# Transformer layer: cross attention, self attention, shared and top-two routed experts

A Trainium2 kernel in raw Bass, and a series of changes to it. Each change is traced through the code, then its result is given.

The kernel keeps 512 tokens in `xs` as four tiles of 128 partitions and takes them through cross attention over 1601 context rows, self attention, and a feed-forward with two shared and eight routed experts. Five engine programs run in one block. The step items listed by `plan()` set the order of the attention, shared-expert and routing work, and the routed experts then go through a ring of four weight buffers. Matrix products gather in eight PSUM banks that later stages reuse, and the scalar and vector engines move the results to SBUF. Semaphores with running counts order the engines, and the `link` helpers on the GpSimd and vector engines make an instruction finish before the next one on that engine reads its result.

## The inputs

The reference program's inputs, by name, type and shape:

~~~text
x: float32 [8, 64, 256]
ctx_1024: float32 [8, 1601, 256]
L0_xattn_Wq: float32 [256, 256]
L0_xattn_bq: float32 [256]
L0_xattn_Wk: float32 [256, 256]
L0_xattn_bk: float32 [256]
L0_xattn_Wv: float32 [256, 256]
L0_xattn_bv: float32 [256]
L0_xattn_Wo: float32 [256, 256]
L0_xattn_bo: float32 [256]
L0_attn_Wq: float32 [256, 256]
L0_attn_bq: float32 [256]
L0_attn_Wk: float32 [256, 256]
L0_attn_bk: float32 [256]
L0_attn_Wv: float32 [256, 256]
L0_attn_bv: float32 [256]
L0_ffn_centroids: float32 [8, 256]
L0_ffn_routing_bias: float32 [8]
L0_ffn_Wfc_r: float32 [8, 1024, 256]
L0_ffn_Wproj_r: float32 [8, 256, 1024]
L0_ffn_Wfc_sh: float32 [2, 1024, 256]
L0_ffn_Wproj_sh: float32 [2, 256, 1024]
~~~

## The kernel

This version passes the check below. Parts that the changes do not touch are left out, as marked.

~~~python
from contextlib import ExitStack
import concourse.bass as bass
from concourse import mybir
ALU = mybir.AluOpType
ACT = mybir.ActivationFunctionType
AX_X = mybir.AxisListType.X
F32 = mybir.dt.float32
F32R = mybir.dt.float32r
U32 = mybir.dt.uint32
P = 128
D = 256
C = D // P
B, SQ, KV = 8, 64, 1601
T = B // 2
N = B * SQ
F = 1024
J = F // P
SHARED, ROUTED, TOP = 2, 8, 2
KT = -(-KV // P)
KREM = KV - (KT - 1) * P
BANK = 512
SCH = -(-KV // BANK)
TG = -(-KT // 4)
STEP_W = C * P + D
EPS = 1e-5
SCALE = 1.0 / 16.0
MASKED = -3.0e38
OVER = (TOP * N - ROUTED) // P
SLOTS = ROUTED + OVER
DIRECT = 2
RING = 4
LEAD = 3
HALF = N // 2
UNITS = 2 * SHARED * J
TAIL = 2
XWQT, XWKT, XWVT, XWO, AWQ, AWK, AWVT = range(7)
XBQ, XBK, XBV, ABQ, ABK, CENT = range(6)
NCOLS = CENT + ROUTED
WARM = 10
def scols(ch):
    return slice(ch * BANK, min(KV, (ch + 1) * BANK))
def plan():
    order = []
    def having(first, *names):
        return [(name, first) for name in names] if first >= 0 else []
    for t in range(T - 1):
        c, late = t - 1, t - 2
        order += [("T", t, 0), *having(late, "probT"), ("T", t, 1), *having(c, "mixT"), ("T", t, 2),
                  *having(late, "z"), ("T", t, 3), *having(c, "proj"), *having(late, "norm3"), *having(c, "norm2")]
        if t == 0:
            order += [("bias_folds", ), ("W", t, 0, 4)]
        order += [("S", t + 1, 0), ("S", t + 1, 1), *having(c, "xn2T"), *having(late, "xn3T", "xl"),
                  ("S", t + 1, 2), *having(c, "tq"), ("S", t + 1, 3), ("exp", t + 1, 0), ("exp", t + 1, 1),
                  *([("W", t, 0, 3)] if t else []), *having(c, "sc", "v", "exp2"),
                  ("exp", t + 1, 2), ("exp", t + 1, 3), ("W", t, 3 if t else 4, KT)]
    t, c, late = T - 1, T - 2, T - 3
    order += [("T", t, 0), ("T", t, 1), ("probT", late), ("mixT", c), ("T", t, 2), ("z", late), ("T", t, 3),
              ("proj", c), ("W", t, 0, 1), ("split", 0), ("norm3", late), ("W", t, 1, 2), ("norm2", c),
              ("W", t, 2, 4), ("split", 1), ("split", 2), ("split", 3), ("split", 4), ("W", t, 4, 8), ("xn2T", c),
              ("W", t, 8, 9), ("xn3T", late), ("W", t, 9, 12), ("split", 5), ("xl", late), ("W", t, 12, KT),
              ("tq", c), ("v", c), ("mixT", t), ("sc", c), ("hid", 0), ("split", 6), ("proj", t), ("route", 0),
# ... lines 62 to 81 left out
def build(nc, x_d, ctx_d, ctx_rest_d, ctxT_start_d, ctxT_rest_d, squares_d, cols_d, rows_d, experts_d, out_d, slot_x_d, results_d):
    with ExitStack() as whole:
        def sb(name, shape, dt=F32, stack=whole):
            return stack.enter_context(nc.sbuf_tensor(name, shape, dt))
        def sem(name):
            return whole.enter_context(nc.semaphore(name))
        ident = sb("ident", [P, P])
        mask = sb("mask", [P, P])
        neghalf = sb("neghalf", [P, T])
        tri = sb("tri", [P, P], F32R)
        ones_r = sb("ones_r", [P, P], F32R)
        ones = sb("ones", [P, P])
        iota8 = sb("iota8", [P, T, ROUTED])
        iota128 = sb("iota128", [P, ROUTED])
        over_no = sb("over_no", [P, OVER, ROUTED])
        empty_row = sb("empty_row", [P, D + 2])
        cols = sb("cols", [P, C, NCOLS])
# ... lines 99 to 113 left out
        lsum = sb("lsum", [P, 2, SCH])
        linv = sb("linv", [P, 2])
        c2 = sb("c2", [P, 1])
        small2 = sb("small2", [P, 8])
        nb2 = sb("nb2", [P, 1])
        lsum2 = sb("lsum2", [P, 2])
        rz = sb("rz", [P, 2, T, ROUTED])
        sg = sb("sg", [P, 2, T, ROUTED])
        top8 = sb("top8", [P, T, 8])
        idx8 = sb("idx8", [P, T, 8], U32)
        idxf = sb("idxf", [P, T, TOP])
        hot = sb("hot", [P, TOP, T, ROUTED])
        gat = sb("gat", [P, TOP, T, ROUTED])
        chosen = sb("chosen", [P, T, ROUTED], F32R)
        before = sb("before", [P, T + 1, ROUTED], F32R)
        rank = sb("rank", [P, T, ROUTED])
        count = sb("count", [P, ROUTED])
        over = sb("over", [P, 3, ROUTED])
        ones8 = sb("ones8", [P, ROUTED])
        after = sb("after", [P, OVER, ROUTED])
        expert_f = sb("expert_f", [P, SLOTS])
# ... lines 135 to 202 left out
        psum = whole.enter_context(nc.psum_tensor("psum", [P, 8 * BANK], F32))
        def bank(b, lo=0, n=BANK):
            return psum[:, b * BANK + lo:b * BANK + lo + n]
        PT = 4
        PO = 6
        CHAIN = 7
        def chain_bank(t):
            return CHAIN if t < T - 1 else PT + 1
        V_BANKS = (PT, PT, 3, PT + 1)
        LATE_BANKS = (PO, 3, CHAIN, PT + 1)
# ... lines 213 to 259 left out
        H_BANKS, TAIL_BANKS = (0, 1, 4), (7, 5)
        SHARED_BANK = 2
        SLOT_OUT_BANKS, SLOT_X_BANK = (4, 6), 5
        ROUTE_BANK, RANK_BANK = 6, 7
        ORDER = plan()
        NORMS = {item: 2 + n for n, item in enumerate(item for item in ORDER if item[0] in ("proj", "z"))}
        def unit_at(n):
            return n // (2 * J), n % J, (n // J) % 2
        def hidden_bank(n):
            return H_BANKS[n % LEAD] if n < UNITS - TAIL else TAIL_BANKS[n - (UNITS - TAIL)]
        block = whole.enter_context(nc.Block())
        @block.sync
        def _(sp):
            sp.dma_start(squares[:, 0:2], squares_d[:, 0:2]).then_inc(query_squares_in, 16)
            sp.dma_start(cols[:, :, :], cols_d.rearrange("(c p) n -> p c n", p=P)).then_inc(cols_in, 16)
            def load_ctxT(t):
                if t >= 2:
                    sp.wait_ge(scores_ps, SCH * (t - 1))
                for half, part in enumerate((ctxT_start_d, ctxT_rest_d)):
                    sp.dma_start(ctxT[t % 2][half][:, :, :, :], part[t]).then_inc(ctxT_in[t % 2][half], 16)
            def load_ctx(t):
                if t >= 2:
                    sp.wait_ge(pv_ps, t - 1)
                sp.dma_start(ctx[t % 2][:, :, 0:KT - 1, :], ctx_d[t]).then_inc(ctx_in[t % 2], 16)
                sp.dma_start(ctx[t % 2][0:KREM, :, KT - 1, :], ctx_rest_d[t]).then_inc(ctx_rest_in[t % 2], 16)
            load_ctxT(0)
            sp.dma_start(squares[:, 2:7], squares_d[:, 2:7]).then_inc(squares_in, 16)
            load_ctx(0)
            load_ctxT(1)
            sp.dma_start(rows[:, :], rows_d.partition_broadcast(P)).then_inc(rows_in, 16)
            for t in range(1, T - 1):
                load_ctxT(t + 1)
# ... lines 292 to 296 left out
            sp.dma_start(raw[1][:, :, :], experts_d[1]).then_inc(raw_in[1], 16)
            sp.wait_ge(consts, 7)
            sp.dma_start(slot_x_d.rearrange("(s p) d -> p s d", p=P),
                         empty_row[:, :].unsqueeze(1).to_broadcast([P, SLOTS, D + 2])).then_inc(slots_zeroed, 16)
            sp.dma_start(results_d[0:TOP * N].rearrange("(s p) d -> p s d", p=P),
                         empty_row[:, 0:D].unsqueeze(1).to_broadcast([P, TOP * T, D])).then_inc(results_zeroed, 16)
            def load(b, expert):
                sp.dma_start(ring[b][:, :, :], experts_d[bass.ds(expert + SHARED, 1)].rearrange("e p j w -> p (e j) w")
                             ).then_inc(ring_in[b], 16)
# ... lines 306 to 313 left out
            def load_rows(b, slot):
                sp.dma_start(xrow[:, b, :], slots_x[:, bass.ds(slot, 1), :].rearrange("p s d -> p (s d)")
                             ).then_inc(xrow_in[b], 16)
# ... lines 317 to 336 left out
            for half in range(2):
                sp.wait_ge(y_ready, half + 1)
                sp.dma_start(out_d[half * HALF:(half + 1) * HALF, :].rearrange("(t p) d -> p t d", p=P),
                             xs[:, 2 * half:2 * half + 2, :]).then_inc(y_out, 16)
            sp.wait_ge(y_out, 16 * 2)
        @block.gpsimd
        def _(pool):
            own = [0]
            def link(ins):
                own[0] += 1
                ins.then_inc(pool_own, 1)
                pool.wait_ge(pool_own, own[0])
            pool.memset(neghalf[:, :], -0.5).then_inc(consts, 1)
            link(pool.memset(ident[:, :], 0.0))
            pool.affine_select(out=ident[:, :], in_=ident[:, :], compare_op=ALU.not_equal, fill=1.0, base=0,
                               pattern=[[-1, P]], channel_multiplier=1).then_inc(consts, 1)
            pool.memset(ones[:, :], 1.0).then_inc(consts, 1)
            link(pool.memset(mask[:, :], 0.0))
            link(pool.affine_select(out=mask[:, :], in_=mask[:, :], compare_op=ALU.is_ge, fill=MASKED, base=0,
                                    pattern=[[-1, P]], channel_multiplier=1))
            pool.memset(mask[SQ:P, 0:SQ], MASKED).then_inc(consts, 1)
            pool.wait_ge(consts, 4)
            pool.tensor_copy(ones_r[:, :], ones[:, :])
            pool.affine_select(out=tri[:, :], in_=ones[:, :], compare_op=ALU.is_ge, fill=0.0, base=-1,
                               pattern=[[1, P]], channel_multiplier=-1).then_inc(consts, 1)
            link(pool.memset(empty_row[:, :], 0.0))
            pool.iota(empty_row[:, D:D + 1], pattern=[[0, 1]], base=TOP * N, channel_multiplier=1,
                      allow_small_or_imprecise_dtypes=True).then_inc(consts, 1)
            pool.wait_ge(consts, 6)
            link(pool.iota(iota128[:, :], pattern=[[P, ROUTED]], base=0, channel_multiplier=0,
                           allow_small_or_imprecise_dtypes=True))
            link(pool.iota(over_no[:, :, :], pattern=[[1, OVER], [0, ROUTED]], base=0, channel_multiplier=0,
                           allow_small_or_imprecise_dtypes=True))
            link(pool.iota(expert_f[:, :], pattern=[[1, SLOTS]], base=0, channel_multiplier=0,
                           allow_small_or_imprecise_dtypes=True))
            link(pool.iota(xn[:, :, D], pattern=[[P, T]], base=0, channel_multiplier=1,
                           allow_small_or_imprecise_dtypes=True))
            link(pool.tensor_copy(before[:, 0, :], empty_row[:, 0:ROUTED]))
            link(pool.memset(ones8[:, :], 1.0))
            pool.iota(iota8[:, :, :], pattern=[[0, T], [1, ROUTED]], base=0, channel_multiplier=0,
                      allow_small_or_imprecise_dtypes=True).then_inc(consts, 1)
            pool.wait_ge(consts, 7)
            pool.wait_ge(var_ready, 1)
            pool.tensor_tensor(rstd[:, :], veps[:, :], neghalf[:, :], ALU.pow).then_inc(rstd_ready, 1)
# ... lines 381 to 389 left out
            pool.iota(second[:, :, D], pattern=[[P, T]], base=N, channel_multiplier=1,
                      allow_small_or_imprecise_dtypes=True).then_inc(second_ready, 1)
            for t in range(T):
                pool.wait_ge(xn3_ready, t + 1)
# ... lines 394 to 398 left out
            for k, rows_k in enumerate((xn, second)):
                for t in range(T):
                    pool.indirect_dma_start(out=slot_x_d,
                                            out_offset=bass.IndirectOffsetOnAxis(ap=rows_of[:, k, t:t + 1], axis=0),
                                            in_=rows_k[:, t, :], in_offset=None).then_inc(scattered, 16)
            for t in range(T):
                pool.tensor_tensor(xs[:, t, :], xs[:, t, :], xn[:, t, 0:D], ALU.add).then_inc(x3_ready, 1)
            def place_last(n):
                slot = SLOTS - DIRECT + n
# ... lines 408 to 414 left out
            for slot in range(SLOTS - DIRECT):
# ... lines 416 to 422 left out
                pool.indirect_dma_start(out=results_d,
                                        out_offset=bass.IndirectOffsetOnAxis(ap=result_row[:, slot:slot + 1], axis=0),
                                        in_=y_rows[:, slot, :], in_offset=None).then_inc(y_rows_out, 16)
            place_last(1)
        @block.tensor
        def _(pe):
            def mm(out, lhsT, rhs, first, last):
                return pe.matmul(out, lhsT, rhs, start=first, stop=last)
            def fold(b, left, right):
                for m in range(C):
                    for k in range(C):
                        ins = mm(bank(b, m * D, D), squares[:, left, k, m * P:(m + 1) * P],
                                 squares[:, right, k, 0:D], k == 0, k == C - 1)
                ins.then_inc(fold_ps, 1)
            def fold_vec(b, at, left, col):
                for m in range(C):
                    for k in range(C):
                        ins = mm(bank(b, at + m, 1), squares[:, left, k, m * P:(m + 1) * P],
                                 cols[:, k, col:col + 1], k == 0, k == C - 1)
                return ins
            def fold_row(b, spread, right):
                for k in range(C):
                    ins = mm(bank(b, 0, D + 1), bcast[:, spread, k, :], squares[:, right, k, :], k == 0, k == C - 1)
                return ins
            pe.wait_ge(warm_ready, 1)
            for _ in range(WARM):
                mm(bank(CHAIN, 0, P), sm[:, :], sm[:, :], True, True)
            pe.wait_ge(query_squares_in, 16)
            fold(0, XWQT, XWKT)
            pe.wait_ge(cols_in, 16)
            fold_vec(1, D + 1, XWKT, XBQ)
            pe.wait_ge(bcast_ready, 1)
            fold_row(1, 0, XWQT).then_inc(fold_ps, 1)
            pe.wait_ge(consts, 7)
            for t in range(T):
                pe.wait_ge(xn1_ready, t + 1)
# ... lines 459 to 528 left out
            def chain_mixT(t):
                pe.wait_ge(mix_ready, t + 1)
                if t == 0:
                    pe.wait_ge(fold_dve, 4)
                if 1 <= t < T - 1:
                    pe.wait_ge(sm_ready, t)
# ... lines 535 to 544 left out
            def chain_xn2T(t):
                pe.wait_ge(xn2_ready, t + 1)
                for c in range(C):
                    ins = pe.transpose(bank(chain_bank(t), c * P, P), xn[:, t, c * P:(c + 1) * P], ident[:, :])
                ins.then_inc(xn2T_ps, 1)
# ... lines 550 to 558 left out
            def chain_scores(t):
                pe.wait_ge(tq_sb, C * (t + 1))
                for c in range(C):
                    ins = mm(bank(chain_bank(t), 0, P), tq[:, c, :], xn2T[:, c, :], c == 0, c == C - 1)
                ins.then_inc(sc2_ps, 1)
# ... lines 564 to 571 left out
            def chain_prob2T(t):
                pe.wait_ge(prob2_ready, t + 1)
                pe.wait_ge(v_sb, t + 1)
                if t == 0:
                    pe.wait_ge(mix_ready, 2)
                pe.transpose(bank(LATE_BANKS[t], 0, P), prob2[:, :], ident[:, :]).then_inc(prob2T_ps, 1)
            def chain_z(t):
                pe.wait_ge(prob2T_sb, t + 1)
                mm(bank(LATE_BANKS[t], 0, D), prob2T[:, :], v2[:, :], True, True).then_inc(z_ps, 1)
            def chain_xn3T(t):
                pe.wait_ge(xn3_ready, t + 1)
                for c in range(C):
                    ins = pe.transpose(bank(LATE_BANKS[t], c * P, P), xn[:, t, c * P:(c + 1) * P], ident[:, :])
                ins.then_inc(xn3T_ps, 1)
# ... lines 586 to 598 left out
            pe.wait_ge(q_sb, 2)
            pe.wait_ge(bcast_ready, 2)
            for k in range(C):
                ins = mm(bank(PO, 0, D), bcast[:, 1, k, :], squares[:, XWO, k, 0:D], k == 0, k == C - 1)
            ins.then_inc(fold_ps, 1)
            pe.wait_ge(fold_act, 3)
            def bias_folds():
                fold_vec(CHAIN, D + 1, AWK, ABQ)
                pe.wait_ge(bcast_ready, 3)
                fold_row(CHAIN, 2, AWQ).then_inc(fold_ps, 1)
            def route(t):
                pe.wait_ge(xn3T_sb, t + 1)
                for c in range(C):
                    ins = mm(bank(ROUTE_BANK, t * ROUTED, ROUTED), xT[:, c, t * P:(t + 1) * P],
                             cols[:, c, CENT:CENT + ROUTED], c == 0, c == C - 1)
                ins.then_inc(route_ps, 1)
            def ranks():
                pe.wait_ge(chosen_ready, 1)
                mm(bank(RANK_BANK, 0, (T + 1) * ROUTED), ones_r[:, :], before[:, :, :].rearrange("p t e -> p (t e)"),
                   True, False)
                mm(bank(RANK_BANK, 0, T * ROUTED), tri[:, :], chosen[:, :, :].rearrange("p t e -> p (t e)"),
                   False, True).then_inc(rank_ps, 1)
            def hidden(n, tok):
                w, j, _ = unit_at(n)
                h = bank(hidden_bank(n), 0, tok.stop - tok.start)
                parts = ((0, xh), (0, xl), (1, xh))
                for c in range(C):
                    for p, (wp, xp) in enumerate(parts):
                        ins = mm(h, parted[w][:, j, wp, c * P:(c + 1) * P], xp[:, c, tok],
                                 c == 0 and p == 0, c == C - 1 and p == len(parts) - 1)
                ins.then_inc(hidden_ps, 1)
# ... lines 630 to 650 left out
            def slot_rows(b, n):
                pe.wait_ge(xrow_in[b], 16 * n)
                for c in range(C):
                    ins = pe.transpose(bank(SLOT_X_BANK, c * P, P), xrow[:, b, c * P:(c + 1) * P], ident[:, :])
                ins.then_inc(xrowT_ps, 1)
# ... lines 656 to 662 left out
            def slot_hidden(b, half):
                for j in range(4 * half, 4 * half + 4):
                    for c in range(C):
                        ins = mm(bank(H_BANKS[half], (j % 4) * P, P), ring[b][:, j, c * P:(c + 1) * P],
                                 xrowT[:, c, :], c == 0, c == C - 1)
                ins.then_inc(slot_hidden_ps, 1)
            def slot_start(slot, b, n):
                pe.wait_ge(ring_in[b], 16 * n)
                pe.wait_ge(xrowT_sb, slot + 1)
                slot_hidden(b, 0)
# ... lines 673 to 684 left out
            def combine(n, tiles):
                pe.wait_ge(places_ready, n + 1)
                for part, ready in ((last_hi, last_hi_ready), (last_lo, last_lo_ready)):
                    pe.wait_ge(ready, n + 1)
                    for t in tiles:
                        ins = pe.matmul(bank(SHARED_BANK + t // 2, (t % 2) * D, D),
                                        places[:, n, t * P:(t + 1) * P], part[:, n, :],
                                        start=False, stop=n == DIRECT - 1 and part is last_lo, skip_group_check=True)
                ins.then_inc(combined_ps, 1)
            def slot_step(slot, b, n, last=False):
                slot_hidden(b, 1)
                after, n_after = (b + 1) % RING, n + (b + 1) // RING
# ... lines 697 to 714 left out
            unit_down(UNITS - 2)
            combine(1, range(2))
            unit_down(UNITS - 1)
            combine(1, range(2, T))
        @block.scalar
        def _(act):
            act.dma_start(xs[:, :, :], x_d.rearrange("(t p) d -> p t d", p=P)).then_inc(x_in, 16)
            act.wait_ge(fold_ps, 1)
            act.activation(aq[:, :, :].rearrange("p c d -> p (c d)"), bank(0), ACT.Copy, scale=SCALE
                           ).then_inc(fold_act, 1)
            for h in range(2):
                act.wait_ge(xT_ps, h + 1)
                act.activation(xT[:, :, 2 * h * P:2 * (h + 1) * P].rearrange("p c (t n) -> p t c n", t=2),
                               bank(PT + h).rearrange("p (t c n) -> p t c n", t=2, c=C), ACT.Copy
                               ).then_inc(xT_sb, 1)
            act.wait_ge(fold_dve, 1)
            for h in range(2):
                act.wait_ge(q_ps, h + 1)
# ... lines 733 to 737 left out
            def exps(t, ch):
                act.wait_ge(nb_ready, t + 1)
                s = scols(ch)
                act.activation(prob[:, s], psum[:, s], ACT.Exp, bias=nb[:, :], accum_out=lsum[:, t % 2, ch:ch + 1]
                               ).then_inc(exp_done, 1)
            def probT_copy(t, g):
                if g == 1:
                    return
                act.wait_ge(probT_ps, TG * t + g + 1)
                if g == TG - 1:
                    ins = act.activation(probT[0:KREM, KT - 1, :], bank(PT + g % 2, 0, P)[0:KREM, :], ACT.Copy)
                else:
                    ins = act.activation(probT[:, 4 * g:4 * g + 4, :].rearrange("p k n -> p (k n)"),
                                         bank(PT + g % 2), ACT.Copy)
                ins.then_inc(probT_act, 1)
            def xn2T_copy(t):
                act.wait_ge(xn2T_ps, t + 1)
                act.activation(xn2T[:, :, :].rearrange("p c n -> p (c n)"), bank(chain_bank(t), 0, D), ACT.Copy
                               ).then_inc(xn2T_sb, 1)
            def tq_copy(t):
                act.wait_ge(tq_ps, t + 1)
                if t == 0:
                    act.wait_ge(fold_dve, 3)
                for c in range(C):
                    act.activation(tq[:, c, :], bank(chain_bank(t), c * P, P), ACT.Identity,
                                   bias=vecs[:, C + c:C + c + 1]).then_inc(tq_sb, 1)
            def exp2(t):
                act.wait_ge(nb2_ready, t + 1)
                act.activation(prob2[:, :], sm[:, :], ACT.Exp, bias=nb2[:, :], accum_out=lsum2[:, t % 2:t % 2 + 1]
                               ).then_inc(prob2_ready, 1)
            def prob2T_copy(t):
                act.wait_ge(prob2T_ps, t + 1)
                act.activation(prob2T[:, :], bank(LATE_BANKS[t], 0, P), ACT.Copy).then_inc(prob2T_sb, 1)
            def xn3T_copy(t):
                tok = slice(t * P, (t + 1) * P)
# ... lines 773 to 775 left out
                act.wait_ge(xn3T_sb, t + 1)
                act.activation(xh[:, :, tok], xT[:, :, tok], ACT.Copy).then_inc(xh_ready, 1)
            def split_high(j, w):
                act.activation(parted[w][:, j, 0, :], raw[w][:, j, :], ACT.Copy).then_inc(whi_ready, 1)
            def split(q):
                e, j = q // J, q % J
# ... lines 782 to 788 left out
            def stage(n):
# ... lines 790 to 794 left out
                if n >= LEAD:
                    act.wait_ge(down_ps, n - LEAD + 1)
                act.activation(hhi[:, n % LEAD, :], hraw[:, n % LEAD, :], ACT.Copy).then_inc(hhi_ready, 1)
            def route():
                act.wait_ge(rz_ready, 2)
                act.activation(sg[:, :, :, :].rearrange("p a t e -> p (a t e)"),
                               rz[:, :, :, :].rearrange("p a t e -> p (a t e)"), ACT.Exp, scale=-1.0
                               ).then_inc(sig_ready, 1)
            def gates():
                act.wait_ge(gap_ready, 1)
                act.activation(gap[:, :], gap[:, :], ACT.Tanh, scale=0.5).then_inc(tanh_done, 1)
            def split_down(b, half):
                steps = slice(4 * half, 4 * half + 4)
                act.activation(dhi[b % 2][:, steps, :], ring[b][:, steps, C * P:STEP_W], ACT.Copy
                               ).then_inc(dhi_ready, 1)
            def first_split_down(half):
                act.wait_ge(ring_in[0], 16)
                split_down(0, half)
            for ch in range(SCH):
                exps(0, ch)
            act.wait_ge(fold_ps, 3)
            act.activation(wvo[:, :, :].rearrange("p c d -> p (c d)"), bank(PT), ACT.Copy).then_inc(fold_act, 1)
            act.wait_ge(fold_ps, 4)
            act.activation(a2[:, :, :].rearrange("p c d -> p (c d)"), bank(PT + 1), ACT.Copy, scale=SCALE
# ... lines 819 to 826 left out
            def slot_features(slot, half):
                act.wait_ge(slot_hidden_ps, 2 * slot + half + 1)
                act.activation(slot_h[:, half, :], bank(H_BANKS[half]), ACT.Gelu).then_inc(slot_gelu, 1)
                act.wait_ge(slot_gelu, 2 * slot + half + 1)
                act.activation(slot_hhi[:, half, :], slot_h[:, half, :], ACT.Copy).then_inc(slot_hhi_ready, 1)
            def last_high(n, b):
                slot = SLOTS - DIRECT + n
                act.wait_ge(slot_down_ps, slot + 1)
                act.wait_ge(noted, slot + 1)
                act.activation(last_hi[:, n, :], bank(SLOT_OUT_BANKS[b % 2], 0, D), ACT.Copy,
                               scale=slot_notes[:, slot, 1:2]).then_inc(last_hi_ready, 1)
            def slot_step(slot, b, n, last=False):
                slot_features(slot, 1)
                if not last:
# ... lines 841 to 858 left out
        def _(dve):
            own = [0]
            def link(ins):
                own[0] += 1
                ins.then_inc(dve_own, 1)
                dve.wait_ge(dve_own, own[0])
            def stats_of(t):
                link(dve.bn_stats(stats[:, t, :], xs[:, t, :]))
                link(dve.bn_aggr(mv[:, t, :], stats[:, t, :]))
                dve.tensor_scalar(veps[:, t:t + 1], mv[:, t, 1:2], EPS, None, ALU.add).then_inc(var_ready, 1)
            def norm(t, ready):
                dve.wait_ge(rstd_ready, ready)
                return dve.tensor_scalar(xn[:, t, 0:D], xs[:, t, :], mv[:, t, 0:1], rstd[:, t:t + 1],
                                         ALU.subtract, ALU.mult)
            def q_dot_bk(out, t, attention):
                return dve.tensor_tensor_reduce(product[:, :], xn[:, t, 0:D], wrow[:, attention, 0:D], 1.0,
                                                wrow[:, attention, D:D + 1], ALU.mult, ALU.add, out)
            dve.memset(sm[:, :], 0.0).then_inc(warm_ready, 1)
            dve.wait_ge(x_in, 16)
            for t in range(T):
                ins = dve.bn_stats(stats[:, t, :], xs[:, t, :])
            link(ins)
            for t in range(T):
                ins = dve.bn_aggr(mv[:, t, :], stats[:, t, :])
            link(ins)
            dve.tensor_scalar(veps[:, :], mv[:, :, 1], EPS, None, ALU.add).then_inc(var_ready, 1)
            dve.wait_ge(consts, 7)
            dve.wait_ge(cols_in, 16)
            def spread(n, col):
                for c in range(C):
                    ins = dve.tensor_scalar(bcast[:, n, c, :], ones[:, :], cols[:, c, col:col + 1], None, ALU.mult)
                ins.then_inc(bcast_ready, 1)
            spread(0, XBK)
            dve.wait_ge(rstd_ready, 1)
            for t in range(T):
                dve.tensor_scalar(xn[:, t, 0:D], xs[:, t, :], mv[:, t, 0:1], rstd[:, t:t + 1],
                                  ALU.subtract, ALU.mult).then_inc(xn1_ready, 1)
            dve.wait_ge(fold_ps, 2)
            dve.tensor_scalar(wrow[:, 0, :], bank(1, 0, D + 1), SCALE, None, ALU.mult)
            dve.tensor_scalar(vecs[:, 0:C], bank(1, D + 1, C), SCALE, None, ALU.mult).then_inc(fold_dve, 1)
            dve.wait_ge(fold_dve, 1)
            for t in range(T):
                link(q_dot_bk(cq[:, t:t + 1], t, 0))
            spread(1, XBV)
            spread(2, ABK)
            def max_chunk(t, ch):
                dve.wait_ge(scores_ps, SCH * t + ch + 1)
                ins = dve.tensor_reduce(cmax[:, ch:ch + 1], psum[:, scols(ch)], AX_X, ALU.max)
                if ch == SCH - 1:
                    link(ins)
                    link(dve.tensor_reduce(small[:, 0:1], cmax[:, :], AX_X, ALU.max))
                    link(dve.tensor_tensor(small[:, 1:2], small[:, 0:1], cq[:, t:t + 1], ALU.add))
                    if t >= 1:
                        dve.wait_ge(exp_done, SCH * t)
                    dve.tensor_tensor(nb[:, :], cq[:, t:t + 1], small[:, 1:2], ALU.subtract).then_inc(nb_ready, 1)
            for ch in range(SCH):
                max_chunk(0, ch)
            dve.wait_ge(fold_ps, 5)
            dve.tensor_copy(mix[:, :], bank(PO, 0, D)).then_inc(fold_dve, 1)
            def bias_folds():
                dve.wait_ge(fold_ps, 6)
                dve.tensor_scalar(vecs[:, C:2 * C], bank(CHAIN, D + 1, C), SCALE, None, ALU.mult).then_inc(fold_dve, 1)
                dve.tensor_scalar(wrow[:, 1, :], bank(CHAIN, 0, D + 1), SCALE, None, ALU.mult).then_inc(fold_dve, 1)
                dve.wait_ge(fold_dve, 2)
                dve.wait_ge(rows_in, 16)
                link(dve.tensor_tensor(mix[:, :], mix[:, :], rows[:, 0:D], ALU.add))
                for t in range(T):
                    ins = dve.tensor_tensor(xs[:, t, :], xs[:, t, :], mix[:, :], ALU.add)
                link(ins)
            def probT_copy(t, g):
                if g == 1:
                    dve.wait_ge(probT_ps, TG * t + g + 1)
                    dve.tensor_copy(probT[:, 4 * g:4 * g + 4, :].rearrange("p k n -> p (k n)"),
                                    bank(PT + g % 2)).then_inc(probT_dve, 1)
            def mix_scale(t):
# ... lines 934 to 936 left out
                dve.wait_ge(pv_ps, t + 1)
                dve.tensor_scalar(mix[:, :], bank(PO, 0, D), linv[:, 0:1], None, ALU.mult).then_inc(mix_ready, 1)
            def mixT_copy(t):
                dve.wait_ge(mixT_ps, t + 1)
                dve.tensor_copy(mixT[:, :, :].rearrange("p c n -> p (c n)"), bank(chain_bank(t), 0, D)
                                ).then_inc(mixT_sb, 1)
            def x1_add(t):
                dve.wait_ge(proj_ps, t + 1)
                dve.tensor_tensor(xs[:, t, :], bank(chain_bank(t), 0, D), xs[:, t, :], ALU.add).then_inc(x1_ready, 1)
            def norm2(t):
                norm(t, NORMS["proj", t]).then_inc(xn2_ready, 1)
            def c2_dot(t):
                dve.wait_ge(xn2_ready, t + 1)
                dve.wait_ge(fold_dve, 4)
                q_dot_bk(c2[:, :], t, 1).then_inc(c2_sb, 1)
            def softmax2(t):
                dve.wait_ge(sc2_ps, t + 1)
                dve.wait_ge(c2_sb, t + 1)
                dve.tensor_tensor(sm[:, :], bank(chain_bank(t), 0, P), mask[:, :], ALU.add).then_inc(sm_ready, 1)
                dve.wait_ge(sm_ready, t + 1)
                link(dve.tensor_reduce(small2[:, 0:1], sm[:, :], AX_X, ALU.max))
                link(dve.tensor_tensor(small2[:, 1:2], small2[:, 0:1], c2[:, :], ALU.add))
                dve.tensor_tensor(nb2[:, :], c2[:, :], small2[:, 1:2], ALU.subtract).then_inc(nb2_ready, 1)
            def v_copy(t):
                dve.wait_ge(v_ps, t + 1)
                dve.tensor_tensor(v2[:, :], bank(V_BANKS[t], 0, D), rows[:, D:2 * D], ALU.add).then_inc(v_sb, 1)
            def x2_add(t):
                dve.wait_ge(prob2_ready, t + 1)
                link(dve.reciprocal(linv[:, 1:2], lsum2[:, t % 2:t % 2 + 1]))
                dve.wait_ge(z_ps, t + 1)
                dve.scalar_tensor_tensor(xs[:, t, :], bank(LATE_BANKS[t], 0, D), linv[:, 1:2], xs[:, t, :],
                                         ALU.mult, ALU.add).then_inc(x2_ready, 1)
                dve.wait_ge(x2_ready, t + 1)
                stats_of(t)
            def norm3(t):
                norm(t, NORMS["z", t]).then_inc(xn3_ready, 1)
            def split_x(t):
                tok = slice(t * P, (t + 1) * P)
                dve.wait_ge(xh_ready, t + 1)
                dve.tensor_tensor(xl[:, :, tok], xT[:, :, tok], xh[:, :, tok].bitcast(F32), ALU.subtract
                                  ).then_inc(xl_ready, 1)
            def x1_stats(t):
                x1_add(t)
                dve.wait_ge(x1_ready, t + 1)
                stats_of(t)
            def weigh(t, k0, k1):
                if k1 == KT:
                    mix_scale(t)
            def split_low(q, j, w):
                dve.wait_ge(whi_ready, q + 1)
                dve.tensor_tensor(parted[w][:, j, 1, :], raw[w][:, j, :], parted[w][:, j, 0, :].bitcast(F32),
                                  ALU.subtract).then_inc(wlo_ready, 1)
            def stage(n):
                dve.wait_ge(hhi_ready, n + 1)
                dve.tensor_tensor(hlo[:, n % LEAD, :], hraw[:, n % LEAD, :], hhi[:, n % LEAD, :].bitcast(F32),
                                  ALU.subtract).then_inc(hlo_ready, 1)
            def route():
# ... lines 994 to 996 left out
                dve.tensor_tensor(rz[:, 1, :, :], z,
                                  rows[:, 2 * D:2 * D + ROUTED].unsqueeze(1).to_broadcast([P, T, ROUTED]),
                                  ALU.add).then_inc(rz_ready, 1)
            def top2():
                dve.wait_ge(sig_ready, 1)
                sgf = sg[:, :, :, :].rearrange("p a t e -> p (a t e)")
                link(dve.tensor_scalar(sgf, sgf, 1.0, None, ALU.add))
                link(dve.reciprocal(sgf, sgf))
# ... lines 1005 to 1011 left out
            def mark():
                link(dve.tensor_copy(idxf[:, :, :], idx8[:, :, 0:TOP]))
                for k in range(TOP):
                    ins = dve.tensor_tensor(hot[:, k, :, :], iota8[:, :, :],
                                            idxf[:, :, k:k + 1].to_broadcast([P, T, ROUTED]), ALU.is_equal)
                link(ins)
            def choices():
                link(dve.tensor_tensor(chosen[:, :, :], hot[:, 0, :, :], hot[:, 1, :, :], ALU.add))
                for t in range(1, T + 1):
                    ins = dve.tensor_tensor(before[:, t, :], before[:, t - 1, :].bitcast(F32),
                                            chosen[:, t - 1, :].bitcast(F32), ALU.add)
                    if t < T:
                        link(ins)
                ins.then_inc(chosen_ready, 1)
            def place():
                dve.wait_ge(rank_ps, 1)
                dve.tensor_copy(rank[:, :, :].rearrange("p t e -> p (t e)"), bank(RANK_BANK, 0, T * ROUTED))
                link(dve.tensor_copy(count[:, :], bank(RANK_BANK, T * ROUTED, ROUTED)))
                link(dve.tensor_scalar(over[:, 0, :], count[:, :], P + 0.5, None, ALU.is_gt))
                for most in (2 * P, 3 * P):
                    link(dve.scalar_tensor_tensor(over[:, 0, :], count[:, :], most + 0.5, over[:, 0, :],
                                                  ALU.is_gt, ALU.add))
            def place_experts():
                link(dve.tensor_tensor_scan(over[:, 1, :], ones8[:, :], over[:, 0, :], 0.0, ALU.mult, ALU.add))
                link(dve.tensor_tensor(over[:, 2, :], over[:, 1, :], over[:, 0, :], ALU.subtract))
                link(dve.tensor_scalar(base[:, 0, :], over[:, 2, :], ROUTED - 1.0, float(P), ALU.add, ALU.mult))
                link(dve.tensor_tensor(base[:, 1, :], iota128[:, :], base[:, 0, :], ALU.subtract))
# ... lines 1039 to 1064 left out
            def gates():
                dve.wait_ge(tanh_done, 1)
                for k, rows_k in enumerate((xn, second)):
                    ins = dve.tensor_scalar(rows_k[:, :, D + 1], gap[:, :], 0.5 - k, 0.5, ALU.mult, ALU.add)
                ins.then_inc(notes_ready, 1)
# ... lines 1070 to 1074 left out
                                ).then_inc(noted, 1)
            def split_down(slot, b, half):
                steps = slice(4 * half, 4 * half + 4)
                dve.wait_ge(dhi_ready, 2 * slot + half + 1)
                dve.tensor_tensor(dlo[b % 2][:, steps, :], ring[b][:, steps, C * P:STEP_W],
                                  dhi[b % 2][:, steps, :].bitcast(F32), ALU.subtract).then_inc(dlo_ready, 1)
            mine = {"T": probT_copy, "bias_folds": bias_folds, "S": max_chunk, "W": weigh, "mixT": mixT_copy, "proj": x1_stats,
                    "norm2": norm2, "norm3": norm3,
                    "tq": c2_dot, "sc": softmax2, "v": v_copy, "z": x2_add, "xl": split_x,
                    "split": lambda q: split_low(q, q % J, q // J % 2),
                    "feat": stage, "rz": route, "top2": top2,
                    "indices": indices, "hot": mark, "choices": choices, "place": place,
                    "place_experts": place_experts, "place_rows": place_rows, "place_tokens": place_tokens,
# ... lines 1088 to 1092 left out
            def low_features(slot, half):
                dve.wait_ge(slot_hhi_ready, 2 * slot + half + 1)
                dve.tensor_tensor(slot_hlo[:, half, :], slot_h[:, half, :], slot_hhi[:, half, :].bitcast(F32),
                                  ALU.subtract).then_inc(slot_hlo_ready, 1)
            def add_picked(k):
                dve.wait_ge(x3_ready, T)
                dve.wait_ge(picked_in[k], 16)
                link(dve.tensor_tensor(xs[:, :, :], xs[:, :, :], picked[:, k, :, :], ALU.add))
            def last_low(n, b):
# ... lines 1102 to 1104 left out
                dve.scalar_tensor_tensor(last_lo[:, n, :], bank(SLOT_OUT_BANKS[b % 2], 0, D), slot_notes[:, slot, 1:2],
                                         last_hi[:, n, :].bitcast(F32), ALU.mult, ALU.subtract
                                         ).then_inc(last_lo_ready, 1)
            def slot_step(slot, b, direct=None):
                last = direct == DIRECT - 1
                if not last:
# ... lines 1111 to 1121 left out
                else:
                    dve.wait_ge(slot_down_ps, slot + 1)
                    dve.wait_ge(noted, slot + 1)
                    dve.tensor_scalar(y_rows[:, bass.ds(slot, 1), :].rearrange("p s d -> p (s d)"),
                                      bank(SLOT_OUT_BANKS[b % 2], 0, D),
                                      slot_notes[:, bass.ds(slot, 1), 1:2].rearrange("p s n -> p (s n)"), None,
                                      ALU.mult).then_inc(y_rows_ready, 1)
                if not last:
                    split_down(slot + 1, (b + 1) % RING, 1)
# ... lines 1131 to 1139 left out
            for half in range(2):
                dve.wait_ge(combined_ps, DIRECT - 1 + half + 1)
                flat = xs[:, 2 * half:2 * half + 2, :].rearrange("p t d -> p (t d)")
                dve.tensor_tensor(flat, bank(SHARED_BANK + half), flat, ALU.add).then_inc(y_ready, 1)
def kernel(**inputs):
    import numpy as np
# ... lines 1146 to 1149 left out
    def up(w):
        return w.reshape(-1, J, P, C, P).transpose(0, 4, 1, 3, 2).reshape(-1, P, J, C * P)
    def down(w):
        return w.reshape(-1, D, J, P).transpose(0, 3, 2, 1)
# ... lines 1154 to 1156 left out
                       a["L0_attn_bq"], a["L0_attn_bk"], a["L0_attn_bv"]])
    squares = np.concatenate([squares, beside[:, :, None]], axis=2)
    ctx = a["ctx_1024"].reshape(T, 2, KV, D)
    whole = (KT - 1) * P
    ctxT = ctx.reshape(T, 2, KV, C, P).transpose(0, 4, 1, 3, 2)
    arrays = {
        "x_in_dram": a["x"].reshape(N, D),
        "ctx_dram": ctx[:, :, :whole].reshape(T, 2, KT - 1, P, D).transpose(0, 3, 1, 2, 4),
        "ctx_rest_dram": ctx[:, :, whole:].transpose(0, 2, 1, 3),
        "ctxT_start_dram": ctxT[..., :2 * BANK],
        "ctxT_rest_dram": ctxT[..., 2 * BANK:],
        "squares_dram": squares.reshape(7, C, P, D + 1).transpose(2, 0, 1, 3),
        "cols_dram": np.concatenate([np.stack([a["L0_xattn_bq"], a["L0_xattn_bk"], a["L0_xattn_bv"],
# ... lines 1170 to 1178 left out
    args = [nc.dram_tensor(k, v.shape, mb.dt.from_np(v.dtype), kind="ExternalInput").ap() for k, v in arrays.items()]
    out = nc.dram_tensor("out_dram", (N, D), mb.dt.float32, kind="ExternalOutput").ap()
    slot_x = nc.dram_tensor("slot_x_dram", (SLOTS * P, D + 2), mb.dt.float32, kind="Internal").ap()
    results = nc.dram_tensor("results_dram", (TOP * N + SLOTS * P, D), mb.dt.float32, kind="Internal").ap()
# ... lines 1183 to 1186 left out
~~~

## The check

Each version is built for the chip and then run in the instruction-level simulator with its race detector on. The run must end, and the outputs must be finite and agree with the reference within bounds. A version can fail by a data race (a PSUM bank conflict among them), a semaphore race, a deadlock, NaN or inf, wrong values, a read of memory that it has not written, or a refusal by the build. The simulator fills memory that was never written with NaN and refuses most reads of bytes that still belong to an earlier tile.

## Change 1, to the kernel above

~~~diff
--- before.py
+++ after.py
@@ -88,8 +88,7 @@
         ident = sb("ident", [P, P])
         mask = sb("mask", [P, P])
         neghalf = sb("neghalf", [P, T])
-        tri = sb("tri", [P, P], F32R)
-        ones_r = sb("ones_r", [P, P], F32R)
+        tri = sb("tri", [P, P])
         ones = sb("ones", [P, P])
         iota8 = sb("iota8", [P, T, ROUTED])
         iota128 = sb("iota128", [P, ROUTED])
@@ -124,8 +123,9 @@
         idxf = sb("idxf", [P, T, TOP])
         hot = sb("hot", [P, TOP, T, ROUTED])
         gat = sb("gat", [P, TOP, T, ROUTED])
-        chosen = sb("chosen", [P, T, ROUTED], F32R)
-        before = sb("before", [P, T + 1, ROUTED], F32R)
+        chosen = sb("chosen", [P, T, ROUTED])
+        before = sb("before", [P, T, ROUTED])
+        total = sb("total", [P, ROUTED])
         rank = sb("rank", [P, T, ROUTED])
         count = sb("count", [P, ROUTED])
         over = sb("over", [P, 3, ROUTED])
@@ -356,8 +356,8 @@
                                     pattern=[[-1, P]], channel_multiplier=1))
             pool.memset(mask[SQ:P, 0:SQ], MASKED).then_inc(consts, 1)
             pool.wait_ge(consts, 4)
-            pool.tensor_copy(ones_r[:, :], ones[:, :])
-            pool.affine_select(out=tri[:, :], in_=ones[:, :], compare_op=ALU.is_ge, fill=0.0, base=-1,
+            link(pool.memset(tri[:, :], 1.0))
+            pool.affine_select(out=tri[:, :], in_=tri[:, :], compare_op=ALU.is_ge, fill=0.0, base=-1,
                                pattern=[[1, P]], channel_multiplier=-1).then_inc(consts, 1)
             link(pool.memset(empty_row[:, :], 0.0))
             pool.iota(empty_row[:, D:D + 1], pattern=[[0, 1]], base=TOP * N, channel_multiplier=1,
@@ -614,10 +614,11 @@
                 ins.then_inc(route_ps, 1)
             def ranks():
                 pe.wait_ge(chosen_ready, 1)
-                mm(bank(RANK_BANK, 0, (T + 1) * ROUTED), ones_r[:, :], before[:, :, :].rearrange("p t e -> p (t e)"),
+                mm(bank(RANK_BANK, 0, T * ROUTED), tri[:, :], chosen[:, :, :].rearrange("p t e -> p (t e)"),
                    True, False)
-                mm(bank(RANK_BANK, 0, T * ROUTED), tri[:, :], chosen[:, :, :].rearrange("p t e -> p (t e)"),
-                   False, True).then_inc(rank_ps, 1)
+                mm(bank(RANK_BANK, 0, T * ROUTED), ones[:, :], before[:, :, :].rearrange("p t e -> p (t e)"),
+                   False, True)
+                mm(bank(RANK_BANK, T * ROUTED, ROUTED), ones[:, :], total[:, :], True, True).then_inc(rank_ps, 1)
             def hidden(n, tok):
                 w, j, _ = unit_at(n)
                 h = bank(hidden_bank(n), 0, tok.stop - tok.start)
@@ -1017,12 +1018,10 @@
                 link(ins)
             def choices():
                 link(dve.tensor_tensor(chosen[:, :, :], hot[:, 0, :, :], hot[:, 1, :, :], ALU.add))
-                for t in range(1, T + 1):
-                    ins = dve.tensor_tensor(before[:, t, :], before[:, t - 1, :].bitcast(F32),
-                                            chosen[:, t - 1, :].bitcast(F32), ALU.add)
-                    if t < T:
-                        link(ins)
-                ins.then_inc(chosen_ready, 1)
+                for t in range(1, T):
+                    link(dve.tensor_tensor(before[:, t, :], before[:, t - 1, :], chosen[:, t - 1, :], ALU.add))
+                dve.tensor_tensor(total[:, :], before[:, T - 1, :], chosen[:, T - 1, :], ALU.add
+                                  ).then_inc(chosen_ready, 1)
             def place():
                 dve.wait_ge(rank_ps, 1)
                 dve.tensor_copy(rank[:, :, :].rearrange("p t e -> p (t e)"), bank(RANK_BANK, 0, T * ROUTED))
~~~

The change makes `tri`, `chosen` and `before` plain F32, drops `ones_r`, and computes the counts from a new `total` buffer with a third matmul in `ranks`. Two things are to be checked: whether the third matmul's start flag in `RANK_BANK` leaves the finished rank sums intact, and whether every part of `before` and `total` is written before `ranks` reads it.

`ranks` issues three matmuls into bank 7. The first, `tri` with `chosen`, has start True; the second, `ones` with `before`, has start False and stop True. Both write columns 0 to 31, since `T * ROUTED` is 32. The third writes columns 32 to 39 with start True. The Trainium skill's page "PSUM — Partial Sum Buffer" states that such a start clears written bits over the bank, not data. The rank group is already closed, so its sums stay. Matmuls complete in program order, so the one `rank_ps` increment, on the third, covers all that `place` copies.

`before` has four slots. GpSimd fills slot 0 by `link(pool.tensor_copy(before[:, 0, :], empty_row[:, 0:ROUTED]))`, ahead of the `iota8` instruction that gives the seventh `consts` increment, and the vector engine waits for 7. `choices` writes slots 1 to 3, each under `link`, so each addition reads a finished slot. `total` then adds slot 3 of `before` and of `chosen`, and carries `chosen_ready`, for which `ranks` waits. Every slot is written before the matmuls read it.

Verdict: it passes the check.

Result: the version passed the check.

## Change 2, on top of change 1

~~~diff
--- before.py
+++ after.py
@@ -52,7 +52,7 @@
         order += [("S", t + 1, 0), ("S", t + 1, 1), *having(c, "xn2T"), *having(late, "xn3T", "xl"),
                   ("S", t + 1, 2), *having(c, "tq"), ("S", t + 1, 3), ("exp", t + 1, 0), ("exp", t + 1, 1),
                   *([("W", t, 0, 3)] if t else []), *having(c, "sc", "v", "exp2"),
-                  ("exp", t + 1, 2), ("exp", t + 1, 3), ("W", t, 3 if t else 4, KT)]
+                  ("exp", t + 1, 2), ("exp", t + 1, 3), *([] if t else [("x_bias", )]), ("W", t, 3 if t else 4, KT)]
     t, c, late = T - 1, T - 2, T - 3
     order += [("T", t, 0), ("T", t, 1), ("probT", late), ("mixT", c), ("T", t, 2), ("z", late), ("T", t, 3),
               ("proj", c), ("W", t, 0, 1), ("split", 0), ("norm3", late), ("W", t, 1, 2), ("norm2", c),
@@ -270,7 +270,7 @@
         block = whole.enter_context(nc.Block())
         @block.sync
         def _(sp):
-            sp.dma_start(squares[:, 0:2], squares_d[:, 0:2]).then_inc(query_squares_in, 16)
+            sp.dma_start(xs[:, :, :], x_d).then_inc(x_in, 16)
             sp.dma_start(cols[:, :, :], cols_d.rearrange("(c p) n -> p c n", p=P)).then_inc(cols_in, 16)
             def load_ctxT(t):
                 if t >= 2:
@@ -371,7 +371,7 @@
                            allow_small_or_imprecise_dtypes=True))
             link(pool.iota(xn[:, :, D], pattern=[[P, T]], base=0, channel_multiplier=1,
                            allow_small_or_imprecise_dtypes=True))
-            link(pool.tensor_copy(before[:, 0, :], empty_row[:, 0:ROUTED]))
+            link(pool.memset(before[:, 0, :], 0.0))
             link(pool.memset(ones8[:, :], 1.0))
             pool.iota(iota8[:, :, :], pattern=[[0, T], [1, ROUTED]], base=0, channel_multiplier=0,
                       allow_small_or_imprecise_dtypes=True).then_inc(consts, 1)
@@ -719,7 +719,13 @@
             combine(1, range(2, T))
         @block.scalar
         def _(act):
-            act.dma_start(xs[:, :, :], x_d.rearrange("(t p) d -> p t d", p=P)).then_inc(x_in, 16)
+            act.dma_start(squares[:, 0:2], squares_d[:, 0:2]).then_inc(query_squares_in, 16)
+            act.wait_ge(consts, 7)
+            act.wait_ge(cols_in, 16)
+            for n, col in enumerate((XBK, XBV, ABK)):
+                for c in range(C):
+                    ins = act.activation(bcast[:, n, c, :], ones[:, :], ACT.Copy, scale=cols[:, c, col:col + 1])
+                ins.then_inc(bcast_ready, 1)
             act.wait_ge(fold_ps, 1)
             act.activation(aq[:, :, :].rearrange("p c d -> p (c d)"), bank(0), ACT.Copy, scale=SCALE
                            ).then_inc(fold_act, 1)
@@ -884,12 +890,6 @@
             link(ins)
             dve.tensor_scalar(veps[:, :], mv[:, :, 1], EPS, None, ALU.add).then_inc(var_ready, 1)
             dve.wait_ge(consts, 7)
-            dve.wait_ge(cols_in, 16)
-            def spread(n, col):
-                for c in range(C):
-                    ins = dve.tensor_scalar(bcast[:, n, c, :], ones[:, :], cols[:, c, col:col + 1], None, ALU.mult)
-                ins.then_inc(bcast_ready, 1)
-            spread(0, XBK)
             dve.wait_ge(rstd_ready, 1)
             for t in range(T):
                 dve.tensor_scalar(xn[:, t, 0:D], xs[:, t, :], mv[:, t, 0:1], rstd[:, t:t + 1],
@@ -900,8 +900,6 @@
             dve.wait_ge(fold_dve, 1)
             for t in range(T):
                 link(q_dot_bk(cq[:, t:t + 1], t, 0))
-            spread(1, XBV)
-            spread(2, ABK)
             def max_chunk(t, ch):
                 dve.wait_ge(scores_ps, SCH * t + ch + 1)
                 ins = dve.tensor_reduce(cmax[:, ch:ch + 1], psum[:, scols(ch)], AX_X, ALU.max)
@@ -915,16 +913,17 @@
             for ch in range(SCH):
                 max_chunk(0, ch)
             dve.wait_ge(fold_ps, 5)
-            dve.tensor_copy(mix[:, :], bank(PO, 0, D)).then_inc(fold_dve, 1)
+            dve.tensor_copy(v2[:, :], bank(PO, 0, D)).then_inc(fold_dve, 1)
             def bias_folds():
                 dve.wait_ge(fold_ps, 6)
                 dve.tensor_scalar(vecs[:, C:2 * C], bank(CHAIN, D + 1, C), SCALE, None, ALU.mult).then_inc(fold_dve, 1)
                 dve.tensor_scalar(wrow[:, 1, :], bank(CHAIN, 0, D + 1), SCALE, None, ALU.mult).then_inc(fold_dve, 1)
+            def x_bias():
                 dve.wait_ge(fold_dve, 2)
                 dve.wait_ge(rows_in, 16)
-                link(dve.tensor_tensor(mix[:, :], mix[:, :], rows[:, 0:D], ALU.add))
+                link(dve.tensor_tensor(v2[:, :], v2[:, :], rows[:, 0:D], ALU.add))
                 for t in range(T):
-                    ins = dve.tensor_tensor(xs[:, t, :], xs[:, t, :], mix[:, :], ALU.add)
+                    ins = dve.tensor_tensor(xs[:, t, :], xs[:, t, :], v2[:, :], ALU.add)
                 link(ins)
             def probT_copy(t, g):
                 if g == 1:
~~~

The change swaps the queues of two loads, moves the `bcast` fills to the scalar engine, holds the folded bias in `v2`, splits out `x_bias`, and zeroes `before[:, 0, :]` by memset. Two things are to be checked: whether `x_d` has the shape of `xs[:, :, :]` at its `dma_start`, and whether `mine` leads the `x_bias` item to the function `x_bias`.

`"x_in_dram": a["x"].reshape(N, D)` makes `x_d` 512 rows of 256, token by token. The new `sp.dma_start(xs[:, :, :], x_d)` has dropped the rearrange `"(t p) d -> p t d"`, and `xs` is 128 partitions by 4 tiles by 256. Both sides hold 131,072 elements. Paired in order, token r lands at partition r // 4, tile r % 4, so `xs[1, 0, :]` holds token 4 where token 1 belongs.

Everything after the load takes slot (p, t) for token 128t + p: tile t meets `ctx` of step t, and the final store writes `xs` through `out_d` with `"(t p) d -> p t d"`. Output row 1 therefore carries the residual of token 4, and almost every row belongs to another token. The output values are wrong.

There is a second fault. `bias_folds` no longer adds to `xs`; that code is now in `x_bias`, yet the diff adds no key for it, and `mine` still goes from `"bias_folds": bias_folds` straight to `"S": max_chunk`. The item does not lead to the function, so the output bias is missing too. The load comes first, before the first normalization.

Verdict: it gives wrong values.

Result: the version gave wrong values.

~~~text
output 0 (8, 64, 256): relative error 1.259e+00 (under 2e-2 is asked for); farthest at (1, 42, 36): 6.943086624145508 for -6.44257926940918
~~~

## Change 3, on top of change 1

~~~diff
--- before.py
+++ after.py
@@ -52,7 +52,7 @@
         order += [("S", t + 1, 0), ("S", t + 1, 1), *having(c, "xn2T"), *having(late, "xn3T", "xl"),
                   ("S", t + 1, 2), *having(c, "tq"), ("S", t + 1, 3), ("exp", t + 1, 0), ("exp", t + 1, 1),
                   *([("W", t, 0, 3)] if t else []), *having(c, "sc", "v", "exp2"),
-                  ("exp", t + 1, 2), ("exp", t + 1, 3), ("W", t, 3 if t else 4, KT)]
+                  ("exp", t + 1, 2), ("exp", t + 1, 3), *([] if t else [("x_bias", )]), ("W", t, 3 if t else 4, KT)]
     t, c, late = T - 1, T - 2, T - 3
     order += [("T", t, 0), ("T", t, 1), ("probT", late), ("mixT", c), ("T", t, 2), ("z", late), ("T", t, 3),
               ("proj", c), ("W", t, 0, 1), ("split", 0), ("norm3", late), ("W", t, 1, 2), ("norm2", c),
@@ -270,7 +270,7 @@
         block = whole.enter_context(nc.Block())
         @block.sync
         def _(sp):
-            sp.dma_start(squares[:, 0:2], squares_d[:, 0:2]).then_inc(query_squares_in, 16)
+            sp.dma_start(xs[:, :, :], x_d).then_inc(x_in, 16)
             sp.dma_start(cols[:, :, :], cols_d.rearrange("(c p) n -> p c n", p=P)).then_inc(cols_in, 16)
             def load_ctxT(t):
                 if t >= 2:
@@ -719,7 +719,13 @@
             combine(1, range(2, T))
         @block.scalar
         def _(act):
-            act.dma_start(xs[:, :, :], x_d.rearrange("(t p) d -> p t d", p=P)).then_inc(x_in, 16)
+            act.dma_start(squares[:, 0:2], squares_d[:, 0:2]).then_inc(query_squares_in, 16)
+            act.wait_ge(consts, 7)
+            act.wait_ge(cols_in, 16)
+            for n, col in enumerate((XBK, XBV, ABK)):
+                for c in range(C):
+                    ins = act.activation(bcast[:, n, c, :], ones[:, :], ACT.Copy, scale=cols[:, c, col:col + 1])
+                ins.then_inc(bcast_ready, 1)
             act.wait_ge(fold_ps, 1)
             act.activation(aq[:, :, :].rearrange("p c d -> p (c d)"), bank(0), ACT.Copy, scale=SCALE
                            ).then_inc(fold_act, 1)
@@ -884,12 +890,6 @@
             link(ins)
             dve.tensor_scalar(veps[:, :], mv[:, :, 1], EPS, None, ALU.add).then_inc(var_ready, 1)
             dve.wait_ge(consts, 7)
-            dve.wait_ge(cols_in, 16)
-            def spread(n, col):
-                for c in range(C):
-                    ins = dve.tensor_scalar(bcast[:, n, c, :], ones[:, :], cols[:, c, col:col + 1], None, ALU.mult)
-                ins.then_inc(bcast_ready, 1)
-            spread(0, XBK)
             dve.wait_ge(rstd_ready, 1)
             for t in range(T):
                 dve.tensor_scalar(xn[:, t, 0:D], xs[:, t, :], mv[:, t, 0:1], rstd[:, t:t + 1],
@@ -900,8 +900,6 @@
             dve.wait_ge(fold_dve, 1)
             for t in range(T):
                 link(q_dot_bk(cq[:, t:t + 1], t, 0))
-            spread(1, XBV)
-            spread(2, ABK)
             def max_chunk(t, ch):
                 dve.wait_ge(scores_ps, SCH * t + ch + 1)
                 ins = dve.tensor_reduce(cmax[:, ch:ch + 1], psum[:, scols(ch)], AX_X, ALU.max)
@@ -915,16 +913,17 @@
             for ch in range(SCH):
                 max_chunk(0, ch)
             dve.wait_ge(fold_ps, 5)
-            dve.tensor_copy(mix[:, :], bank(PO, 0, D)).then_inc(fold_dve, 1)
+            dve.tensor_copy(v2[:, :], bank(PO, 0, D)).then_inc(fold_dve, 1)
             def bias_folds():
                 dve.wait_ge(fold_ps, 6)
                 dve.tensor_scalar(vecs[:, C:2 * C], bank(CHAIN, D + 1, C), SCALE, None, ALU.mult).then_inc(fold_dve, 1)
                 dve.tensor_scalar(wrow[:, 1, :], bank(CHAIN, 0, D + 1), SCALE, None, ALU.mult).then_inc(fold_dve, 1)
+            def x_bias():
                 dve.wait_ge(fold_dve, 2)
                 dve.wait_ge(rows_in, 16)
-                link(dve.tensor_tensor(mix[:, :], mix[:, :], rows[:, 0:D], ALU.add))
+                link(dve.tensor_tensor(v2[:, :], v2[:, :], rows[:, 0:D], ALU.add))
                 for t in range(T):
-                    ins = dve.tensor_tensor(xs[:, t, :], xs[:, t, :], mix[:, :], ALU.add)
+                    ins = dve.tensor_tensor(xs[:, t, :], xs[:, t, :], v2[:, :], ALU.add)
                 link(ins)
             def probT_copy(t, g):
                 if g == 1:
@@ -1077,7 +1076,7 @@
                 dve.wait_ge(dhi_ready, 2 * slot + half + 1)
                 dve.tensor_tensor(dlo[b % 2][:, steps, :], ring[b][:, steps, C * P:STEP_W],
                                   dhi[b % 2][:, steps, :].bitcast(F32), ALU.subtract).then_inc(dlo_ready, 1)
-            mine = {"T": probT_copy, "bias_folds": bias_folds, "S": max_chunk, "W": weigh, "mixT": mixT_copy, "proj": x1_stats,
+            mine = {"T": probT_copy, "bias_folds": bias_folds, "x_bias": x_bias, "S": max_chunk, "W": weigh, "mixT": mixT_copy, "proj": x1_stats,
                     "norm2": norm2, "norm3": norm3,
                     "tq": c2_dot, "sc": softmax2, "v": v_copy, "z": x2_add, "xl": split_x,
                     "split": lambda q: split_low(q, q % J, q // J % 2),
@@ -1159,7 +1158,7 @@
     whole = (KT - 1) * P
     ctxT = ctx.reshape(T, 2, KV, C, P).transpose(0, 4, 1, 3, 2)
     arrays = {
-        "x_in_dram": a["x"].reshape(N, D),
+        "x_in_dram": a["x"].reshape(T, P, D).transpose(1, 0, 2),
         "ctx_dram": ctx[:, :, :whole].reshape(T, 2, KT - 1, P, D).transpose(0, 3, 1, 2, 4),
         "ctx_rest_dram": ctx[:, :, whole:].transpose(0, 2, 1, 3),
         "ctxT_start_dram": ctxT[..., :2 * BANK],
~~~

The change swaps two loads' queues, lays `x_in_dram` out by partition, fills `bcast` on the scalar engine, and adds the bias held in `v2` in a separate `x_bias` step. Two things are to be checked: whether `v2` keeps the folded bias until `x_bias` has read it, before `v_copy(0)`, and whether each `bcast_ready` count covers the `bcast` slice its matmul reads.

The vector engine's copy of `bank(PO, 0, D)` into `v2` carries the second `fold_dve` increment, after the one on `vecs`. `x_bias` waits for 2, and increments 3 and 4 come from later instructions of the same FIFO engine, so the copy is finished. `mine` now has `"x_bias": x_bias`, and the item stands in step t = 0. `("v", c)` with c = 0 is listed only for t = 1, so `v_copy(0)` overwrites `v2` after `x_bias` has added it to all four tiles and waited in `link(ins)`. The first `x1_add` also belongs to step 1.

The scalar engine waits for `consts` 7 and `cols_in` 16, then fills slices 0, 1 and 2 of `bcast`, two activations each, the increment on the second. Its queue is FIFO, so counts 1, 2 and 3 cover slices 0, 1 and 2, which the matmuls read after waits for 1, 2 and 3. The fills wait on no tensor-engine result, and the `squares` load is issued before them, so no circle forms. `x_in_dram`, transposed to 128 by 4 by 256, matches `xs` element for element.

Verdict: it passes the check.

Result: the version passed the check.
